# A change to a kernel

A Trainium2 kernel in raw Bass. Each change is traced through the code before it is run; then its result is given, and at the end why.

## The inputs

From the reference program:

~~~python
kernel_name = 'mk_gnn_preln_d4_gnn_r64_8ecb8f'
~~~

The reference program's inputs, by name, type and shape:

~~~text
x: float32 [100000, 96]
src: int32 [25000]
dst: int32 [25000]
edge_attr_17: float32 [25000, 17]
edge_attr_4: float32 [25000, 4]
edge_attr_96: float32 [25000, 96]
L1_gnn_W1: float32 [96, 17]
L1_gnn_b1: float32 [96]
L1_gnn_W2: float32 [96, 96]
L1_gnn_b2: float32 [96]
L1_gnn_Ws: float32 [96, 96]
L1_gnn_bs: float32 [96]
L1_gnn_Wn: float32 [96, 96]
L1_gnn_bn: float32 [96]
L2_gnn_W_node: float32 [96, 96]
L2_gnn_b_node: float32 [96]
L2_gnn_g_node: float32 [96]
L2_gnn_beta_node: float32 [96]
L2_gnn_W_edge: float32 [4, 96]
L2_gnn_b_edge: float32 [96]
L2_gnn_g_edge: float32 [96]
L2_gnn_beta_edge: float32 [96]
L2_gnn_W_msg: float32 [288, 96]
L2_gnn_b_msg: float32 [96]
L2_gnn_g_msg: float32 [96]
L2_gnn_beta_msg: float32 [96]
L3_gnn_Wq: float32 [96, 96]
L3_gnn_bq: float32 [96]
L3_gnn_Wk: float32 [96, 96]
L3_gnn_bk: float32 [96]
L3_gnn_We: float32 [96, 96]
L3_gnn_be: float32 [96]
L3_gnn_Wv: float32 [96, 96]
L3_gnn_bv: float32 [96]
~~~

## The kernel

This version passes the check below. Parts that the changes do not touch are left out, as marked.

~~~python
from contextlib import ExitStack
import concourse.bass as bass
from concourse import mybir
F32 = mybir.dt.float32
F16 = mybir.dt.float16
I32 = mybir.dt.int32
ALU = mybir.AluOpType
ACT = mybir.ActivationFunctionType
D = 96
EP = 125
GT = 4
GE = GT * EP
# ... lines 13 to 32 left out
    before = me.n if me else 0
# ... lines 34 to 64 left out
        before = me.n if me else 0
# ... lines 66 to 88 left out
def build(nc, A, out):
    N = A["x"].shape[0]
    E = A["src"].shape[0]
# ... lines 92 to 107 left out
    x1 = internal("x1_table", N + GE)
# ... lines 109 to 113 left out
    with ctx:
# ... lines 115 to 130 left out
        def two(name):
            return [sem(f"{name}_even"), sem(f"{name}_odd")]
# ... lines 133 to 171 left out
        x1_ready, agg1_ready, zeros_ready = kept_sem("x1_ready"), kept_sem("agg1_ready"), kept_sem("zeros_ready")
        pool_gate, sp_gate = kept_sem("pool_gate"), kept_sem("sp_gate")
        def seen(pool):
            pool.sem_inc(pool_gate, 1)
        def sp_seen(sp):
            sp.sem_inc(sp_gate, 1)
# ... lines 178 to 208 left out
                act.wait_ge(self.var_ready, n)
                act.activation(self.w[0:P, 5, 0:G], self.w[0:P, 4, 0:G], ACT.Sqrt,
                               bias=eps_col[0:P, :], scale=1.0 / D).then_inc(self.root_ready, 1)
            def invert(self, v, me, n, P, G, rstd=None):
                v.wait_ge(self.root_ready, n)
                me.done(v.reciprocal(self.rstd[0:P, 0:G] if rstd is None else rstd, self.w[0:P, 5, 0:G]))
                me.settle()
        def half_count(at):
            return (R // 2) * at.turn + at.slot // 2 + 1
        def is_item(at, items):
            return not at.fixed or 0 <= at.n < items
        def one_group(groups, g):
            return groups[:, bass.ds(g, 1), :, :].rearrange("p g u k -> p (g u) k")
        def edge_row(src, g):
            return src.rearrange("(a n) -> a n", a=1)[:, bass.ds(g * GE, GE)].to_broadcast([EP, GE])
        keep_groups = keep_rows.rearrange("(g u p) k -> p g u k", u=GT, p=EP)
        e4_groups = A["edge_attr_4"].rearrange("(g u p) k -> p g u k", u=GT, p=EP)
        def per_tile(col, g, shape):
            return col[:, bass.ds(GT * g, GT)].rearrange("p (u a) -> p u a", a=1).to_broadcast(shape)
        def same_target(v, S, ROW, g):
            return v.tensor_tensor(S[:, :, :], ROW[:, :].rearrange("p (u e) -> p u e", u=GT), per_tile(dst_f, g, [EP, GT, EP]), ALU.is_equal)
        def by_tile(p, width=D):
            return p[0:EP, 0:GT * width].rearrange("p (u d) -> p u d", u=GT)
        with ExitStack() as c:
            LC = 4
            LH = HI // LC
            AHEAD0 = 24
            tri = lambda a: a * (a + 1) // 2 * EP
            TRI = tri(GT)
            dnext_row = sb("dnext_row", [TC, 2, EP], I32, c)
            dst_row_i = sb("dst_row_i", [TC, 2, EP], I32, c)
            src_row_i = sb("src_row_i", [TC, 2, EP], I32, c)
            rows_f = sb("rows_f", [TC, 3, 2, EP], c=c)
            key_i = sb("key_i", [TC, 2, 2, EP], I32, c)
            key_h = sb("key_h", [TC, 2, 2, EP], F16, c)
            first_i = sb("first_i", [TC, ET], I32, c)
            first_f = sb("first_f", [TC, ET], c=c)
            dnext_f = sb("dnext_f", [EP, ET], c=c)
            last_f = sb("last_f", [EP, ET], c=c)
            bits_i = sb("bits_i", [EP, 6, ET], I32, c)
            lo_f = sb("lo_f", [EP, ET], c=c)
            hi_f = sb("hi_f", [EP, ET], c=c)
            h_f = sb("h_f", [EP, 2, ET], c=c)
            iota_i = sb("iota_i", [EP, IW], I32, c)
            iota_h = sb("iota_h", [EP, IW], F16, c)
            chunk_i = sb("chunk_i", [NP, LC], I32, c)
            chunk_f = sb("chunk_f", [NP, LC], c=c)
            hot_hi = sb("hot_hi", [EP, 2, HI], F16, c)
            hot_lo = sb("hot_lo", [EP, 2, NP], F16, c)
            zero_h = sb("zero_h", [1, NP + HB], F16, c)
            deg_i = sb("deg_i", [NP, 2, HI], I32, c)
            deg_h = sb("deg_h", [NP, 2, LC, LH], F16, c)
            X = sb("l0_x", [EP, ET, D], c=c)
            KEY = [sb(f"l0_key{k}", [NP, 2, GE], F16, c) for k in range(2)]
            HOT = [sb(f"l0_hot{k}", [NP, 2, LC, GE], F16, c) for k in range(2)]
            found = sb("l0_found", [EP, 2, GT, LH], c=c)
            deg = sb("l0_deg", [EP, 2, GT], c=c)
            cap = [sb(f"l0_cap{k}", [EP, 2, GT], c=c) for k in range(2)]
            sq = [sb(f"l0_sq{k}", [EP, 3, GT], c=c) for k in range(2)]
            inv = [sb(f"l0_inv{k}", [EP, 3, GT], c=c) for k in range(2)]
            mean = [sb(f"l0_mean{k}", [EP, GT], c=c) for k in range(2)]
            st = sb("l0_st", [EP, GT, 6], c=c)
            w = sb("l0_w", [EP, 5, GT], c=c)
            fac = [sb(f"l0_fac{k}", [EP, 3, GT], c=c) for k in range(2)]
            MSG = [sb(f"l0_msg{k}", [EP, GT, D], c=c) for k in range(2)]
            TOT = [sb(f"l0_tot{k}", [EP, GT, D], c=c) for k in range(R)]
            S = [sb(f"l0_same{k}", [EP, TRI], c=c) for k in range(2)]
            ROW = [sb(f"l0_row{k}", [EP, GE], I32, c) for k in range(2)]
            earlier = sb("l0_earlier", [EP, GT, GE], F16, c)
            scrap = sb("l0_scrap", [EP, TRI], F16, c)
            to = [sb(f"l0_to{k}", [EP, GT], I32, c) for k in range(R)]
            spare_i = sb("l0_spare_i", [EP, GT], I32, c)
            spare = sb("l0_spare", [EP, GT], c=c)
            dup = sb("l0_dup", [EP, GT], c=c)
            off = sb("l0_off", [EP, 2, GT], c=c)
            e4 = [sb(f"e4_{k}", [EP, GT, 5], c=c) for k in range(R)]
            e4T = sb("e4T", [5, GE], c=c)
            efs = sb("efs", [D, GE], c=c)
            plook = pb("l0_plook", [NP, GT, 512], c)
            ptot = [pb(f"l0_ptot{k}", [EP, 512], c) for k in range(2)]
# ... lines 289 to 294 stand in the diff
            s_key, s_row, s_e4, s_gat = two("l0_key_loaded"), two("l0_row_loaded"), ring_sems("e4_loaded"), ring_sems("l0_gathered")
            s_a, s_look, s_deg2, s_root = sem("l0_hots_ready"), sem("l0_looked_up"), sem("l0_var_ready"), sem("l0_root_ready")
            s_same, s_fac, s_msg, s_sum = sem("l0_same_ready"), sem("l0_factors_ready"), sem("l0_messages_ready"), sem("l0_summed")
            s_tot, s_to, s_sent = sem("l0_totals_ready"), sem("l0_targets_ready"), sem("l0_added")
            s_e4t, s_e4c, s_ef, s_efr, s_efs = sem("e4_turned"), sem("e4_copied"), sem("ef_made"), sem("ef_relu"), sem("ef_counted")
            row = lambda n: A[n].rearrange("(a n) -> a n", a=1)
            turned = lambda n: A[n].rearrange("o i -> i o")
            loads = [
                (Wedge[0:4, :], A["L2_gnn_W_edge"]), (Wedge[4:5, :], row("L2_gnn_b_edge")),
                (W1T[0:17, :], turned("L1_gnn_W1")), (W1T[17:18, :], row("L1_gnn_b1")),
                (W2T[0:D, :], turned("L1_gnn_W2")), (W2T[D:D + 1, :], row("L1_gnn_b2")),
                (WsT[0:D, :], turned("L1_gnn_Ws")), (WsT[D:D + 1, :], row("L1_gnn_bs")),
                (WnT[:, :], turned("L1_gnn_Wn")), (bn_row[D:D + 1, :], row("L1_gnn_bn")),
                (Wnode[0:D, :], A["L2_gnn_W_node"]), (Wnode[D:D + 1, :], row("L2_gnn_b_node")),
                (Wmsg[:, :, :], A["L2_gnn_W_msg"].rearrange("(k i) o -> i k o", k=3)),
                (WkV[0:D, 0:D], A["L3_gnn_Wk"]), (WkV[0:D, D:2 * D], A["L3_gnn_Wv"]),
                (WkV[D:D + 1, 0:D], row("L3_gnn_bk")), (WkV[D:D + 1, D:2 * D], row("L3_gnn_bv")),
                (Wq[0:D, :], A["L3_gnn_Wq"]), (Wq[D:D + 1, :], row("L3_gnn_bq")),
                (We[0:D, :], A["L3_gnn_We"]), (We[D:D + 1, :], row("L3_gnn_be")),
            ] + [(cols[:, k:k + 1], A[n].rearrange("(p a) -> p a", a=1)) for k, n in enumerate(
                ("L2_gnn_b_node", "L2_gnn_g_node", "L2_gnn_beta_node", "L2_gnn_g_edge",
                 "L2_gnn_beta_edge", "L2_gnn_b_msg", "L2_gnn_g_msg", "L2_gnn_beta_msg"))]
            NWE, NW = 16 * 2, 16 * len(loads)
            NROWS = 16 * 4
            half = TC * EP
            PIECES = 16
            piece = N // PIECES
            def tiles_of(n):
                return A[n].rearrange("(h t e) -> t h e", h=2, e=EP)
            def key_group(g):
                return key_table.rearrange("w (a n) -> a w n", a=1)[:, :, bass.ds(g * GE, GE)].to_broadcast([NP, 2, GE])
            with nc.Block() as block:
                @block.sync
                def _(sp):
                    with nc.allow_non_contiguous_dma(reason="small weights, and the first target of every tile, once"):
                        sp.dma_start(src_row_i[:, :, :], tiles_of("src")).then_inc(s_rows, 16)
                        sp.dma_start(dst_row_i[:, :, :], tiles_of("dst")).then_inc(s_rows, 16)
                        sp.wait_ge(s_fill, 1)
                        sp.dma_start(dnext_row[:, 0, :], A["dst"][1:1 + half].rearrange("(t e) -> t e", e=EP)).then_inc(s_rows, 16)
# ... lines 334 to 341 stand in the diff
                        sp.dma_start(key_table.rearrange("w (h t e) -> t w h e", h=2, e=EP)[:, 0], key_h[:, 0, :, :]).then_inc(s_keys, 16)
                        sp.dma_start(key_table.rearrange("w (h t e) -> t w h e", h=2, e=EP)[:, 1], key_h[:, 1, :, :]).then_inc(s_keys, 16)
                        sp.wait_ge(s_keys, 32)
                        def step(at):
                            if is_item(at, GR):
                                free(sp, s_a, at, 2)
                                sp_seen(sp)
                                sp.dma_start(KEY[at.pair()][:, :, :], key_group(at.n)).then_inc(s_key[at.pair()], 16)
                                free(sp, s_same, at, 2)
                                sp_seen(sp)
                                sp.dma_start(ROW[at.pair()][:, :], edge_row(A["src"], at.n)).then_inc(s_row[at.pair()], 16)
                                free(sp, s_e4t, at, R)
                                sp_seen(sp)
                                sp.dma_start(e4[at.slot][:, :, 0:4], one_group(e4_groups, at.n)).then_inc(s_e4[at.slot], 16)
                        pipeline(sp, GR, 0, step)
                        firsts = A["dst"].rearrange("(t e) -> e t", e=EP)[0:1, :]
                        sp.dma_start(first_i[:, :], firsts.to_broadcast([TC, ET])).then_inc(s_first, 16)
                        for o, i in loads[2:]:
                            sp.dma_start(o, i).then_inc(s_w, 16)
                        sp.wait_ge(s_first, 32)
                        sp.wait_ge(s_w, NW)
                @block.gpsimd
                def _(pool):
                    pool.memset(dnext_row[:, :, :], -1).then_inc(s_fill, 1)
                    pool.memset(ident[:, :], 0.0).then_inc(s_fill, 1)
                    pool.memset(tile_sel[:, :, :], 0.0).then_inc(s_fill, 1)
                    pool.memset(earlier[:, :, :], 1.0).then_inc(s_fill, 1)
                    for k in range(R):
                        pool.memset(e4[k][:, :, :], 1.0).then_inc(s_fill, 1)
                    pool.wait_ge(s_fill, 2)
                    pool.affine_select(out=ident[:, :], in_=ident[:, :], compare_op=ALU.not_equal, fill=1.0,
                                       base=0, pattern=[[-1, 128]], channel_multiplier=1).then_inc(s_const, 1)
                    pool.memset(zero_h[:, :], 0.0).then_inc(s_const, 1)
                    pool.iota(iota_i[:, :], pattern=[[1, IW]], base=0, channel_multiplier=0).then_inc(s_const, 1)
                    pool.iota(chunk_i[:, :], pattern=[[NP, LC]], base=0, channel_multiplier=1).then_inc(s_const, 1)
                    pool.iota(spare_i[:, :], pattern=[[EP, GT]], base=N, channel_multiplier=1).then_inc(s_const, 1)
                    pool.memset(eps_col[:, :], LN_EPS).then_inc(s_const, 1)
                    pool.memset(zeros[:, :], 0.0).then_inc(zeros_ready, 1)
                    pool.memset(ones[:, :], 1.0).then_inc(s_const, 1)
                    pool.memset(src_i[:, ET:ET + AHEAD * GT], 0).then_inc(s_const, 1)
                    pool.memset(dst_i[:, ET:ET + AHEAD * GT], 0).then_inc(s_const, 1)
                    pool.memset(end_i[:, ET:ET + AHEAD * GT], 0).then_inc(s_const, 1)
                    pool.wait_ge(s_fill, 4 + R)
                    pool.affine_select(out=earlier[:, :, :], in_=earlier[:, :, :], compare_op=ALU.is_gt, fill=0.0,
                                       base=0, pattern=[[EP, GT], [-1, GE]], channel_multiplier=1).then_inc(s_const, 1)
                    pool.affine_select(out=tile_sel[:, :, :], in_=tile_sel[:, :, :], compare_op=ALU.not_equal, fill=1.0,
                                       base=0, pattern=[[TC, 2], [-1, ET]], channel_multiplier=1).then_inc(s_const, 1)
                    pool.wait_ge(s_ints, 1)
                    seen(pool)
                    def gather(t):
                        g, u = divmod(t, GT)
                        if u == 0 and g >= R:
                            pool.wait_ge(s_gat[g % R], 16 * GT * (g // R))
                            seen(pool)
                        pool.indirect_dma_start(X[:, t, :], None, A["x"], bass.IndirectOffsetOnAxis(ap=dst_i[:, t:t + 1], axis=0)).then_inc(s_gat[g % R], 16)
                    def add(g):
                        pool.wait_ge(s_tot, g + 1)
                        seen(pool)
                        pool.wait_ge(s_to, g + 1)
                        seen(pool)
# ... lines 402 to 408 stand in the diff
                                                    compute_op=ALU.add).then_inc(s_sent, 16)
                    begun = AHEAD0 * GT
                    for t in range(begun):
                        gather(t)
                    for g in range(GR):
                        add(g)
                        upto = max(AHEAD0 * GT + -(-(GR - AHEAD0) * GT * (g + 1) // GR), GT * (g + 5))
                        for t in range(begun, min(ET, upto)):
                            gather(t)
                        begun = max(begun, min(ET, upto))
                    pool.wait_ge(s_join, 2)
                    pool.affine_select(out=joins[:, :, :], in_=joins[:, :, :], compare_op=ALU.is_gt, fill=0.0,
                                       base=0, pattern=[[-TC, 2], [1, ET]], channel_multiplier=-1).then_inc(s_sel, 1)
                    pool.wait_ge(s_sent, 16 * GT * GR)
                @block.scalar
# ... lines 424 to 431 stand in the diff
                    def clear(b, n):
                        act.dma_start(full[:, bass.ds(b, n), :], zeros[:, :].rearrange("p (a n) -> p a n", a=1).to_broadcast([NP, n, NG * D])).then_inc(agg1_ready, 16)
                    def step(at):
                        oo = at.back(2)
                        if is_item(oo, GR):
                            ready(act, s_sum, oo)
                            if not (oo.fixed and oo.n < R):
                                act.wait_ge(s_sent, 16 * GT * (oo.n - R + 1))
                            act.activation(TOT[oo.slot][:, :, :], by_tile(ptot[oo.pair()]), ACT.Copy).then_inc(s_tot, 1)
                        o = at.back(1)
                        if is_item(o, GR):
                            k = o.pair()
                            ready(act, s_e4t, o)
                            free(act, s_ef, o, 1)
                            act.activation(e4T[:, :], pe4[:, 0:GE], ACT.Copy).then_inc(s_e4c, 1)
                            ready(act, s_deg2, o)
                            act.activation(inv[k][:, :, :], sq[k][:, :, :], ACT.Sqrt).then_inc(s_root, 1)
                        if is_item(oo, GR):
                            ready(act, s_ef, oo)
                            free(act, s_efs, oo, 1)
                            act.activation(efs[:, :], pef[:, 0:GE], ACT.Relu).then_inc(s_efr, 1)
                        if is_item(o, GR):
                            k = o.pair()
                            ready(act, s_fac, o)
                            free(act, s_sum, o, 2)
                            for u in range(GT):
                                x = X[:, bass.ds(GT * o.n + u, 1), :].rearrange("p a d -> p (a d)")
                                last = act.activation(MSG[k][:, u, :], x, ACT.Relu, bias=fac[k][:, 2, u:u + 1], scale=fac[k][:, 1, u:u + 1])
                            last.then_inc(s_msg, 1)
                        if is_item(at, GR) and not (at.fixed and 2 * at.n >= FULL):
                            clear(2 * at.n, min(2, FULL - 2 * at.n) if at.fixed else 2)
                    pipeline(act, GR, 2, step)
                @block.tensor
                def _(pe):
                    pe.wait_ge(s_const, 2)
                    for h in range(2):
                        pe.matmul(plook[:, h, 0:HB], zero_h[0:1, 0:NP], zero_h[0:1, NP:NP + HB], start=True, stop=False)
                    pe.wait_ge(s_cols, 3)
                    for n in range(3):
                        for h in range(2):
                            last = pe.transpose(plook[0:EP, 2 + n // 2, (n % 2) * ET + h * TC:(n % 2) * ET + (h + 1) * TC],
                                                rows_f[:, n, h, :], ident[0:TC, 0:TC])
                    last.then_inc(s_turned, 1)
                    def degrees(t):
                        for k in range(2):
                            pe.wait_ge(s_hot, 2 * t + k + 1)
                            for h in range(2):
                                last = pe.matmul(plook[:, h, 0:HB], hot_lo[:, k, :], hot_hi[:, k, h * HB:(h + 1) * HB],
                                                 start=False, stop=False, skip_group_check=True)
                            last.then_inc(s_deg, 1)
                    loop(pe, ET // 2, degrees)
                    for h in range(2):
                        last = pe.matmul(plook[:, h, 0:HB], zero_h[0:1, 0:NP], zero_h[0:1, NP:NP + HB], start=False, stop=True)
                    last.then_inc(s_deg, 1)
                    pe.wait_ge(s_table, 1)
                    pe.wait_ge(s_w, NWE)
                    pe.wait_ge(s_const, 12)
                    def step(at):
                        if is_item(at, GR):
                            H = HOT[at.pair()]
                            ready(pe, s_a, at)
                            free(pe, s_deg2, at, 1)
                            for u in range(GT):
                                for k in range(2):
                                    for j in range(LC):
                                        for s in range(2):
                                            last = pe.matmul(plook[0:EP, u, k * LH:(k + 1) * LH], H[:, k, j, u * EP:(u + 1) * EP], deg_h[:, s, j, :],
                                                             start=(j == 0 and s == 0), stop=(j == LC - 1 and s == 1))
                            last.then_inc(s_look, 1)
                        o = at.back(1)
                        if is_item(o, GR):
                            k = o.pair()
                            ready(pe, s_msg, o)
                            ready(pe, s_same, o)
                            free(pe, s_tot, o, 2)
                            for i in range(GT):
                                for j in range(i, GT):
                                    last = pe.matmul(ptot[k][:, i * D:(i + 1) * D], S[k][:, tri(j) + i * EP:tri(j) + (i + 1) * EP], MSG[k][:, j, :],
                                                     start=(j == i), stop=(j == GT - 1))
                            last.then_inc(s_sum, 1)
# ... lines 512 to 725 left out
        def send(pool, table, rows, idx, s_ready, s_put, top):
            def step(at):
                if is_item(at, GR):
                    ready(pool, s_ready, at)
                    seen(pool)
# ... lines 731 to 738 left out
        with ExitStack() as c:
# ... lines 740 to 760 left out
            ea_groups = A["edge_attr_17"].rearrange("(g u p) k -> p g u k", u=GT, p=EP)
            with nc.Block() as block:
                @block.sync
                def _(sp):
                    sp.wait_ge(s_one, R + 2)
                    def step(at):
                        if is_item(at, GR):
                            free(sp, s_same, at, R)
                            sp_seen(sp)
                            sp.dma_start(ROW[at.slot][:, :], edge_row(A["dst"], at.n)).then_inc(s_row[at.slot], 16)
                            free(sp, s_at, at, R)
                            sp_seen(sp)
# ... lines 773 to 775 left out
                def _(pool):
                    def step(at):
                        if is_item(at, GR):
                            ready(pool, s_staged, at)
                            seen(pool)
                            if not (at.fixed and at.n < R):
                                free(pool, s_c, at, R)
                                seen(pool)
                            for u in range(GT):
                                pool.indirect_dma_start(X[at.slot][:, u, :], None, x1, bass.IndirectOffsetOnAxis(ap=idx[at.slot][:, u:u + 1], axis=0)).then_inc(s_gat[at.slot], 16)
# ... lines 786 to 922 left out
        with ExitStack() as c:
# ... lines 924 to 962 left out
            with nc.Block() as block:
                @block.sync
                def _(sp):
                    def step(at):
                        if is_item(at, NB):
                            P, G = shape(at)
                            free(sp, s_x2, at, R)
                            sp_seen(sp)
                            sp.dma_start(X[at.slot][0:P, 0:G, :].rearrange("p g f -> p (g f)"), one_block(x1, at)).then_inc(s_x[at.slot], 16)
                            free(sp, s_z, at, R)
                            sp_seen(sp)
                            sp.dma_start(AG[at.slot][0:P, 0:G, :].rearrange("p g f -> p (g f)"), one_block(agg1, at)).then_inc(s_a[at.slot], 16)
                        o = at.back(R)
                        if is_item(o, NB):
                            P, G = shape(o)
                            ready(sp, s_x2, o)
                            sp_seen(sp)
# ... lines 980 to 984 left out
                def _(pool):
                    def normalise(at, T, a, src, C, s_d, s_c, s_turned):
                        P, G = shape(at)
                        k = at.pair()
                        if not (at.fixed and at.n < 2):
                            free(pool, s_turned, at, 2)
                            seen(pool)
                        pool.tensor_tensor(C[k][0:P, 0:G, :], src[at.slot][0:P, 0:G, :], over_row(T.mean, P, a, G), ALU.subtract).then_inc(s_d, 1)
                        ready(pool, s_d, at)
                        seen(pool)
                        pool.tensor_tensor(C[k][0:P, 0:G, :], C[k][0:P, 0:G, :], over_row(T.rstd, P, a, G), ALU.mult).then_inc(s_c, 1)
                    def step(at):
                        ready(pool, s_m, at)
                        seen(pool)
# ... lines 999 to 1171 left out
        with ExitStack() as c:
# ... lines 1173 to 1185 left out
            with nc.Block() as block:
                @block.sync
                def _(sp):
                    def step(at):
                        if is_item(at, NB):
                            P, G = shape(at)
                            free(sp, s_xc, at, R)
                            sp_seen(sp)
# ... lines 1194 to 1196 left out
                def _(pool):
                    def step(at):
                        if is_item(at, NB):
                            P, G = shape(at)
                            landed(pool, s_x, at)
                            seen(pool)
                            if not (at.fixed and at.n < 2):
                                free(pool, s_c, at, 2)
                                seen(pool)
                            pool.tensor_tensor(CN[at.pair()][0:P, 0:G, :], X[at.slot][0:P, 0:G, :], kept(mean_n, at, P, G), ALU.subtract).then_inc(s_cn, 1)
                            if not (at.fixed and at.n < R):
                                free(pool, s_o, at, R)
                                seen(pool)
# ... lines 1210 to 1279 left out
        def gather_both(pool, X, table, idx, s_staged, s_done, s_gat):
            def step(at):
                if is_item(at, GR):
                    ready(pool, s_staged, at)
                    seen(pool)
                    if not (at.fixed and at.n < R):
                        free(pool, s_done, at, R)
                        seen(pool)
# ... lines 1288 to 1292 left out
        def load_kept(sp, KP, s_used, s_kp):
            def step(at):
                if is_item(at, GR):
                    free(sp, s_used, at, R)
                    sp_seen(sp)
# ... lines 1298 to 1301 left out
        with ExitStack() as c:
# ... lines 1303 to 1326 left out
            with nc.Block() as block:
                @block.sync
                def _(sp):
                    sp.wait_ge(s_one, R + 3)
                    def step(at):
                        if is_item(at, GR):
                            free(sp, s_same, at, R)
                            sp_seen(sp)
                            sp.dma_start(ROW[at.slot][:, :], edge_row(A["dst"], at.n)).then_inc(s_row[at.slot], 16)
                            free(sp, s_et, at, R)
                            sp_seen(sp)
                            sp.dma_start(E4[at.slot][:, :, 0:4], one_group(e4_groups, at.n)).then_inc(s_e4[at.slot], 16)
                        o = at.back(R)
                        if is_item(o, GR):
                            ready(sp, s_b, o)
                            sp_seen(sp)
# ... lines 1343 to 1532 left out
        with ExitStack() as c:
# ... lines 1534 to 1552 left out
            ea_groups = A["edge_attr_96"].rearrange("(g u p) k -> p g u k", u=GT, p=EP)
            with nc.Block() as block:
                @block.sync
                def _(sp):
                    def step(at):
                        if is_item(at, GR):
                            free(sp, s_same, at, R)
                            sp_seen(sp)
                            sp.dma_start(ROW[at.slot][:, :], edge_row(A["dst"], at.n)).then_inc(s_row[at.slot], 16)
                            free(sp, s_at, at, R)
                            sp_seen(sp)
                            sp.dma_start(EA[at.slot][:, :, :], one_group(ea_groups, at.n)).then_inc(s_ea[at.slot], 16)
                        o = at.back(2)
                        if is_item(o, GR):
                            landed(sp, s_gat, o, 32 * GT)
                            sp_seen(sp)
                            sp.dma_start(one_group(keep_groups, o.n), X[o.slot][:, GT:2 * GT, :]).then_inc(s_keep[o.slot], 16)
                        o = at.back(3)
                        if is_item(o, GR):
                            landed(sp, s_keep, o)
                            sp_seen(sp)
                            ready(sp, s_c, o)
                            sp_seen(sp)
# ... lines 1576 to 1762 left out
~~~

## The check

Each version is built for the chip and then run in the instruction-level simulator with its race detector on. The run must end, and the outputs must be finite and agree with the reference within bounds. A version can fail by a data race, a semaphore race, a deadlock, NaN or inf, wrong values, a read of memory that it has not written, or a refusal by the build. The simulator fills memory that was never written with NaN and refuses most reads of bytes that still belong to an earlier tile.

## Change 1, to the kernel above

~~~diff
--- before.py
+++ after.py
@@ -289,6 +289,7 @@
             pe4 = pb("pe4", [5, 512], c)
             pef = pb("pef", [D, 512], c)
             s_rows, s_w, s_first, s_keys = sem("rows_loaded"), sem("weights_loaded"), sem("firsts_loaded"), sem("keys_stored")
+            s_copy = two("x_copied")
             s_fill, s_vs, s_const, s_sel, s_join = sem("fills_done"), sem("l0_steps"), sem("consts_ready"), sem("selects_ready"), sem("joins_compared")
             s_cols, s_turned, s_ints, s_keyed = sem("rows_as_floats"), sem("rows_turned"), sem("indices_ready"), sem("keys_ready")
             s_hot, s_deg, s_table = sem("hot_ready"), sem("degrees_added"), sem("degree_table_ready")
@@ -334,8 +335,11 @@
                         sp.dma_start(dnext_row[0:TC - 1, 1, :], A["dst"][1 + half:1 + E - EP].rearrange("(t e) -> t e", e=EP)).then_inc(s_rows, 16)
                         sp.dma_start(dnext_row[TC - 1:TC, 1, 0:EP - 1], A["dst"][E - EP + 1:E].rearrange("(a e) -> a e", a=1)).then_inc(s_first, 16)
                         sp.wait_ge(s_rows, NROWS)
-                        for k in range(0, PIECES, 2):
-                            sp.dma_start(x1[piece * k:piece * (k + 1), :], A["x"][piece * k:piece * (k + 1), :]).then_inc(x1_ready, 16)
+                        for k in range(PIECES):
+                            if k > 1:
+                                sp.wait_ge(s_copy[k % 2], 16 * (k // 2))
+                                sp_seen(sp)
+                            sp.dma_start(x1[piece * k:piece * (k + 1), :], A["x"][piece * k:piece * (k + 1), :]).then_inc(s_copy[k % 2], 16)
                         for o, i in loads[0:2]:
                             sp.dma_start(o, i).then_inc(s_w, 16)
                         sp.wait_ge(s_keyed, 1)
@@ -402,7 +406,11 @@
                         if g:
                             pool.wait_ge(s_sent, 16 * GT * g)
                         else:
-                            pool.wait_ge(x1_ready, 16 * (PIECES + 1))
+                            pool.wait_ge(x1_ready, 16)
+                            seen(pool)
+                            for k in range(2):
+                                pool.wait_ge(s_copy[k], 16 * PIECES // 2)
+                                seen(pool)
                         seen(pool)
                         for u in range(GT):
                             pool.indirect_dma_start(x1, bass.IndirectOffsetOnAxis(ap=to[g % R][:, u:u + 1], axis=0), TOT[g % R][:, u, :], None,
@@ -424,8 +432,6 @@
                 def _(act):
                     act.wait_ge(s_rows, NROWS)
                     act.wait_ge(zeros_ready, 1)
-                    for k in range(1, PIECES, 2):
-                        act.dma_start(x1[piece * k:piece * (k + 1), :], A["x"][piece * k:piece * (k + 1), :]).then_inc(x1_ready, 16)
                     act.dma_start(x1[N:N + GE, :].rearrange("(p a) b -> p (a b)", p=EP), zeros[0:EP, 0:GT * D]).then_inc(x1_ready, 16)
                     full = agg1[0:FULL * BLK, :].rearrange("(b p g) f -> p b (g f)", p=NP, g=NG)
                     act.dma_start(agg1[FULL * BLK:N, :].rearrange("(p g) f -> p (g f)", g=TAILG), zeros[0:TAILP, 0:TAILG * D]).then_inc(agg1_ready, 16)
~~~

### Trace

1. The hunks, in order.
- Hunk 1 adds `s_copy = two("x_copied")`, two new semaphores, even and odd.
- Hunk 2 makes the sync queue issue all 16 copies of `A["x"]` into `x1`, instead of the even ones only. They count on `s_copy[k % 2]` instead of `x1_ready`. From k = 2 each is preceded by a wait on `s_copy` and an increment of `sp_gate`.
- Hunk 3 changes the gate of the gpsimd queue before the first scatter-add: `x1_ready` at 16, then both `s_copy` semaphores at `16 * PIECES // 2`, with extra `seen(pool)` calls.
- Hunk 4 removes the odd copies from the scalar queue. The zeroing of `x1[N:N + GE, :]`, counted on `x1_ready`, stays.

2. Are the new names defined before use? `two(name)` is printed and returns `[sem(f"{name}_even"), sem(f"{name}_odd")]`, a list that takes index 0 or 1. `s_copy` is made before `nc.Block()`, next to `s_key` and `s_row`, which come from the same helper. `sp_seen` and `seen` are defined above and take the engine. `sp_seen(sp)` and `seen(pool)` are called that way. The two new semaphores count against the 256 on the core, of which some are reserved. This scope names 38 with them, plus two rings of `R`. The body of `sem` and its reuse across scopes are left out, so the total over the kernel cannot be formed; the growth is two.

3. Is every row of `x1` still written? The old sync loop covered k = 0, 2, ..., 14 and the old scalar loop k = 1, 3, ..., 15. The new `range(PIECES)` gives 0 to 15 with the same slices `piece * k:piece * (k + 1)`. Rows 0 to `16 * piece` are covered exactly as before, each piece once. Rows N to N + GE are still zeroed on the scalar queue. The pieces and the tail are disjoint, so copies in flight together write no common byte, and reading `A["x"]` beside the gathers conflicts with no write.

4. Run the sync loop by hand.
- k = 0: no wait, copy to rows 0 to piece, `s_copy[0]` will reach 16.
- k = 1: no wait, `s_copy[1]` will reach 16.
- k = 2: waits `s_copy[0] >= 16`. Only copy 0 has been issued on that semaphore, so 16 means that all its engines have landed. Then copy 2 is issued.
- k = 3: waits `s_copy[1] >= 16`, met only by copy 1.
- k = 8: waits `s_copy[0] >= 64`. Issued there: copies 0, 2, 4, 6, which is 4 × 16 = 64.
- k = 15: waits `s_copy[1] >= 112`. Issued: copies 1, 3, ..., 13, seven of them, 7 × 16 = 112.

Could a wait be met by a mixture of increments from different copies? The DMA page of the Trainium skill warns that two DMAs in flight on one semaphore can fill a count early. Here each wait equals the sum of everything issued on that semaphore so far, and the next copy on it follows the wait. At most one DMA per semaphore is in flight, so no partial count can stand in for another.

5. Does the increment on `sp_gate` disturb anything? It is `sp.sem_inc(sp_gate, 1)`, called 14 times more here. The same helper is called in other stages from step functions. In the printed lines nothing waits on `sp_gate` or `pool_gate` at any value. The lines around 178 to 208 are left out, so a use there is not visible. The increment sits on the queue after its wait and before the copy, so it adds no edge that could block.

6. The gpsimd gate. In `add(0)` the queue waits `s_tot >= 1`, `s_to >= 1`, then `x1_ready >= 16`. Who increments `x1_ready` now? Only `act.dma_start(x1[N:N + GE, :]...).then_inc(x1_ready, 16)`, so 16 is its full value and means that the tail zeros have landed. The old total was 8 + 8 + 1 = 17 DMAs, 272, equal to `16 * (PIECES + 1)`. The replacement adds up to 16 + 128 + 128 = 272 over three semaphores.

For k = 0, `16 * PIECES // 2` evaluates from the left: 256 // 2 = 128. Eight even copies give 128. For k = 1, eight odd copies give 128. Each is the full and last value, so copies 14 and 15, for which the sync queue itself never waits, are closed here before the first `indirect_dma_start(x1, ...)` with `compute_op=ALU.add`. The skill's warning about an accumulating DMA beside another access of the same bytes is therefore met: every plain write to `x1` has its full count observed.

7. Later adds. For g = 1 the wait is `s_sent >= 16 * GT * 1`, 64, on the same queue that passed the `s_copy` waits earlier. For the last g it is 64 × (GR − 1). Program order on this queue keeps them behind the gate of `add(0)`. The loop variable `k` in the new `for k in range(2)` is local to `add`, and the following `for u in range(GT)` uses `g`, `u`, `R` only. The second `seen(pool)` in a row carries no wait and is one more count.

8. Can the longer sync prologue make a cycle? The sync queue now stalls on its own DMAs only, which need nothing from another engine once issued. Before the loop stands `sp.wait_ge(s_rows, NROWS)`, unchanged. After it come `loads[0:2]`, then `s_keyed`, whose producer works from rows loaded before the loop. The gpsimd queue reaches `add(0)` only after 24 × GT gathers and waits on counts that sync, scalar and vector produce without needing an add: scalar waits on `s_sent` only when `oo.n >= R`. The copies are all issued before the key loads from which group 0's totals follow, so nobody waits backwards.

9. The scalar queue after the removal. Its neighbours are `act.wait_ge(zeros_ready, 1)` and the tail DMA, which reads `zeros` written by the gpsimd memset counted on `zeros_ready`. That wait stays directly in front. `act.wait_ge(s_rows, NROWS)` stays too and is merely stronger than needed. The `agg1` clears count on `agg1_ready`, which no hunk touches.

10. Does another wait still expect 272 on `x1_ready`? Among the printed lines it is named at its creation, in the scalar tail DMA and in `add`. Later stages read `x1` through `indirect_dma_start(X[at.slot]..., x1, ...)` and `one_block(x1, at)` with no printed wait on it. They follow `pool.wait_ge(s_sent, 16 * GT * GR)` at the end of this block, itself behind the `s_copy` gate. A wait in an omitted range cannot be excluded, but none is shown.

11. Operands: the 16 copies are DRAM to DRAM with the same dtype on the sync queue, the form that the even pieces already had. No new cast, transpose or on-chip space comes in.

12. Weighing. No printed line leads to a fault. The riskiest new access is the first scatter-add into rows copied by pieces 14 and 15, and `pool.wait_ge(s_copy[k], 16 * PIECES // 2)` closes it at the full 128 on each semaphore. What remains is the allocation of two semaphores and unseen uses of `x1_ready`. The forecast is that the version passes, with longer sync stalls at the start.

Verdict before the run: it passes the check (chance of passing: 92 in 100).

### Result

The version passed the check. It also gave the right result on a Trainium2 chip.

## Why change 1 passed

A near version failed with a semaphore race:

~~~text
SemaphoreRace: SP (I-62) waits for semaphore $100 x1_ready >= 16, which can be met by SP (I-59) (incremented it to 16) and also by Activation (I-1948) (incremented it to 48): on hardware the wait may pass after either.
~~~

From that version to this one:

~~~diff
--- before.py
+++ after.py
@@ -290,4 +290,5 @@
             pef = pb("pef", [D, 512], c)
             s_rows, s_w, s_first, s_keys = sem("rows_loaded"), sem("weights_loaded"), sem("firsts_loaded"), sem("keys_stored")
+            s_copy = two("x_copied")
             s_fill, s_vs, s_const, s_sel, s_join = sem("fills_done"), sem("l0_steps"), sem("consts_ready"), sem("selects_ready"), sem("joins_compared")
             s_cols, s_turned, s_ints, s_keyed = sem("rows_as_floats"), sem("rows_turned"), sem("indices_ready"), sem("keys_ready")
@@ -337,7 +338,7 @@
                         for k in range(PIECES):
                             if k > 1:
-                                sp.wait_ge(x1_ready, 16 * (k - 1))
+                                sp.wait_ge(s_copy[k % 2], 16 * (k // 2))
                                 sp_seen(sp)
-                            sp.dma_start(x1[piece * k:piece * (k + 1), :], A["x"][piece * k:piece * (k + 1), :]).then_inc(x1_ready, 16)
+                            sp.dma_start(x1[piece * k:piece * (k + 1), :], A["x"][piece * k:piece * (k + 1), :]).then_inc(s_copy[k % 2], 16)
                         for o, i in loads[0:2]:
                             sp.dma_start(o, i).then_inc(s_w, 16)
@@ -406,5 +407,9 @@
                             pool.wait_ge(s_sent, 16 * GT * g)
                         else:
-                            pool.wait_ge(x1_ready, 16 * (PIECES + 1))
+                            pool.wait_ge(x1_ready, 16)
+                            seen(pool)
+                            for k in range(2):
+                                pool.wait_ge(s_copy[k], 16 * PIECES // 2)
+                                seen(pool)
                         seen(pool)
                         for u in range(GT):
~~~

The easiest place to break is the throttle in the sync loop: a wait that must mean one particular copy has landed. In the near version it was `sp.wait_ge(x1_ready, 16 * (k - 1))`, and `x1_ready` also counted every copy plus the scalar queue's tail fill `x1[N:N + GE, :]`. At k = 2 it waits for 16. The message says SP (I-59) can meet this, and so can Activation (I-1948). The first is the increment that brought the count to 16, a sync copy; the second is that tail fill, the only DMA that the scalar queue still counts on `x1_ready`. In the failing run they brought the count to 16 and 48, but no printed line orders those increments.

Here `sp.wait_ge(s_copy[k % 2], 16 * (k // 2))` waits on a semaphore that only sync copies of one parity increment. At k = 2 only copy 0 has been issued on it; at k = 15 seven odd copies make exactly 112. Each wait equals all that was issued, so one increment source and one order can meet it. The DMA page states the rule: one semaphore per in-flight slot, since early engine completions of another DMA can fill the count.

The final gate keeps its strength. `pool.wait_ge(x1_ready, 16)` now means the tail fill alone, and `16 * PIECES // 2` is 128, the full count of eight copies per parity. So all 17 writes have landed before the first accumulating scatter, as the DMA page asks.

The trace in hindsight. The forecast was right. Steps 4 and 6 decided it: the waits of 16, 64 and 112 each equal what was issued on that semaphore, and 16 + 128 + 128 recounts to 272. Step 8 rested on left-out lines when it said what the producer of `s_keyed` works from and that nobody waits backwards; steps 2, 5 and 10 marked their unseen lines openly. The pass settles that the two added semaphores fit, that the extra `sp_gate` increments do no harm, that no deadlock arises in the checked run and that no other wait depends on the old total of `x1_ready`. The trace did not spell out that sharing `x1_ready` with the scalar tail fill, under waits on intermediate counts, would be a semaphore race, though step 4 tested mixed increments.

To carry over. When DMAs are throttled by waits on intermediate counts, check that every increment of its semaphore that such a wait does not count, from any queue, is ordered after the wait or after the increments that the wait counts. When one counter is split, recount that the final gate still covers every DMA.
